# A change to a kernel

A Trainium2 kernel in raw Bass. Each change is traced through the code before it is run; then its result is given, and at the end why.

## The inputs

From the reference program:

~~~python
kernel_name = 'mk_sandwich_d1_jaxref_r8_8c529c'
~~~

The reference program's inputs, by name, type and shape:

~~~text
L0_attn_queries: float32 [8, 512, 128]
L0_attn_keys: float32 [1, 512, 128]
L0_attn_values: float32 [1, 512, 128]
L0_attn_Wq_w: float32 [128, 128]
L0_attn_Wq_b: float32 [128]
L0_attn_Wk_w: float32 [128, 128]
L0_attn_Wk_b: float32 [128]
L0_attn_Wv_w: float32 [128, 128]
L0_attn_Wv_b: float32 [128]
L0_ffn_in_proj_w: float32 [384, 128]
L0_ffn_in_proj_b: float32 [384]
L0_ffn_out_proj_w: float32 [128, 128]
L0_ffn_out_proj_b: float32 [128]
L0_ffn_ln1_g: float32 [128]
L0_ffn_ln1_b: float32 [128]
L0_ffn_ln2_g: float32 [128]
L0_ffn_ln2_b: float32 [128]
L0_ffn_wg: float32 [128, 8]
L0_ffn_w1: float32 [8, 128, 512]
L0_ffn_b1: float32 [8, 512]
L0_ffn_w2: float32 [8, 512, 128]
L0_ffn_b2: float32 [8, 128]
~~~

## The kernel

This version passes the check below. Parts that the changes do not touch are left out, as marked.

~~~python
import math
import numpy as np
P = 128
D = 128
B = 8
S = 512
G = S // P
# ... lines 8 to 13 stand in the diff
QB = 4
NQ = NH * B // QB
TC = S // P
PARTS = 3
PRODUCTS = [(0, 0), (1, 0), (2, 0), (0, 1), (1, 1), (0, 2)]
# ... lines 19 to 24 left out
QPG = 2
# ... lines 26 to 30 left out
        self.engine, self.sem, self.passed, self.base, self.n = engine, sem, passed, 0, 0
    def done(self, ins):
        ins.then_inc(self.sem, 1)
        self.n += 1
        return ins
    def wait(self):
        if isinstance(self.base, int):
            self.engine.wait_ge(self.sem, self.base + self.n)
        else:
            hold(self.engine, self.sem, self.base + self.n, self.passed)
    def enter(self, i, per):
        self.fixed, self.per, self.base, self.n = self.base + self.n, per, i * per + (self.base + self.n), 0
    def leave(self, times):
        assert self.n == self.per, (self.n, self.per)
        self.base, self.n = self.fixed + times * self.per, 0
def build(nc, x, keys, values, wq, bq, wk, bk, wv, bv, win, bin_, wout, bout,
# ... lines 47 to 52 left out
    ADD, SUB, MUL, MAX = ALU.add, ALU.subtract, ALU.mult, ALU.max
    with ExitStack() as ctx:
        def sb(name, shape, dt=F32):
            return ctx.enter_context(nc.sbuf_tensor(name, shape, dt))
        def sem(name):
            return ctx.enter_context(nc.semaphore(name))
        q_dram = nc.dram_tensor("q_parts_dram", (PARTS, P, B * S), BF16, kind="Internal").ap()
        k_dram = nc.dram_tensor("k_rows_dram", (NH, KROWS, S), BF16, kind="Internal").ap()
        a_dram = nc.dram_tensor("attended_dram", (B, NH, DH + 1, S), F32, kind="Internal").ap()
        inv_dram = nc.dram_tensor("inverses_dram", (NH // G, S // D, B, D), F32, kind="Internal").ap()
        ps = ctx.enter_context(nc.psum_tensor("ps", [P, 8, 512], F32))
        X = sb("X", [P, G, B, D])
        XN = sb("XN", [P, G, B, D])
        w_in = sb("w_in", [P, 7, D])
        wT = sb("wT", [P, 7, D])
        bias_col = sb("bias_col", [P, 6])
        bv_row = sb("bv_row", [P, D])
        rows = sb("rows", [P, 5, D])
        wg_sb = sb("wg_sb", [P, E])
        w1T = sb("w1T", [P, 2, FC, D])
# ... lines 73 to 79 stand in the diff
        ident16 = sb("ident16", [P, P], BF16)
        upper = sb("upper", [P, P], BF16)
        all_ones = sb("all_ones", [P, P], BF16)
        same_row = sb("same_row", [P, P])
        first_e = sb("first_e", [P, T * E])
        first_t = sb("first_t", [P, T * E])
        space1, space2, space3 = sb("space1", [P, 4096]), sb("space2", [P, 6144]), sb("space3", [P, 4096])
        space4, space5, space6 = sb("space4", [P, 4096]), sb("space5", [P, 4096]), sb("space6", [P, 4096])
        space7, space8 = sb("space7", [P, 2048]), sb("space8", [P, 2048])
        def view(space, lo, dims, dt=F32, parts=P):
            n = int(np.prod(dims))
            words = n if dt == F32 else n // 2
            v = space[0:parts, lo:lo + words]
            if dt != F32:
                v = v.bitcast(dt)
            names = "abcd"[:len(dims)]
            if len(dims) == 1:
                return v
            return v.rearrange(f"p ({' '.join(names)}) -> p {' '.join(names)}", **dict(zip(names[1:], dims[1:])))
        featT = view(space1, 0, [B, S])
        INV = view(space1, 3072, [B, D])
        YT = view(space1, 0, [G, B, P])
        YT_tiles = view(space1, 0, [G, NT, B, 16])
        q_parts = view(space2, 0, [PARTS, B * S], BF16)
# ... lines 104 to 113 stand in the diff
        v_heads = view(space5, 2048, [TC, NH, 32])
        OT = view(space5, 0, [G, B, P])
        kv_in = view(space6, 0, [2, TC, D])
        kvT = view(space6, 1024, [2, S])
        k_rest = view(space6, 2048, [2, S])
        k_parts = view(space6, 3072, [PARTS, S], BF16)
# ... lines 120 to 128 stand in the diff
        den_sb = sb("den_sb", [P, D])
        st6p = sb("st6p", [P, B, 6])
# ... lines 131 to 139 left out
        st6 = sb("st6", [P, B, 6])
        small = sb("small", [P, 5, B])
        SC = sb("SC", [P, 2 * G, 16, B])
        PC = sb("PC", [P, 2 * G, 16, B])
        mx, sm2 = sb("mx", [P, 2 * G, 16]), sb("sm2", [P, 2 * G, 16])
# ... lines 145 to 163 stand in the diff
        s_ql = [sem(f"stack_loaded{j}") for j in range(4)]
        s_full, s_free = sem("rows_scored"), sem("rows_reduced")
        s_split, s_shift = sem("max_split"), sem("shift_loaded")
        s_sc, s_pr = sem("columns_scored"), sem("probs_ready")
        s_v = sem("v_head_ready")
        s_pv, s_pve = sem("pv_ready"), sem("pv_evacuated")
        s_ast = [sem("attended_stored0"), sem("attended_stored1")]
# ... lines 171 to 179 stand in the diff
        (s_ex, s_ext, s_et, s_av, s_ot) = (sem(n) for n in
            ("probs2_spread", "probs2_turned", "probs2T_copied", "attended2_ready", "attended2_copied"))
        (s_op, s_n3, s_y1, s_lg, s_oh, s_ge, s_cnt, s_gate) = (sem(n) for n in
            ("out_projected", "norm3_done", "y1_ready", "logits_ready", "expert_masks_ready", "gate_exp_done",
             "tokens_counted", "weights_ready"))
        (s_xp, s_we, s_moe, s_n4, s_aff, s_n5, s_y2, s_out) = (sem(n) for n in
# ... lines 186 to 196 stand in the diff
            mean, diff, var, inv = (small[:, j, :] for j in range(4))
            ch.done(dve.tensor_tensor(mean, me, mo, ADD))
            ch.done(dve.tensor_tensor(diff, me, mo, SUB))
            ch.done(dve.tensor_tensor(var, m2e, m2o, ADD))
            ch.wait()
            ch.done(dve.scalar_tensor_tensor(small[:, 4, :], diff, D / 4.0, diff, MUL, MUL))
            ch.done(dve.tensor_scalar(mean, mean, 0.5, None, MUL))
            ch.wait()
            ch.done(dve.tensor_tensor(var, var, small[:, 4, :], ADD))
            ch.wait()
            dve.tensor_scalar(var, var, 1.0 / D, EPS, MUL, ADD).then_inc(s_var, 1)
            dve.wait_ge(s_sd, k + 1)
# ... lines 209 to 216 stand in the diff
            act.activation(small[:, 2, :], small[:, 2, :], ACT.Sqrt).then_inc(s_sd, 1)
        def project_q(act, b):
# ... lines 219 to 232 stand in the diff
            sp.wait_ge(s_out, 16 * G)
        def pool_norm(pool, ch, src, dst):
# ... lines 235 to 266 left out
        def pool_input(pool, ch, g):
# ... lines 268 to 270 left out
            pool.tensor_tensor(XN[:, g], A[:, g], bcast(rows[:, 4, :], B), ADD).then_inc(s_r3, 1)
# ... lines 272 to 274 left out
        def dve_statistics(dve, ready, g, src):
            hold(dve, ready, g + 1, s_passed_dve)
            for b in range(B):
# ... lines 278 to 285 stand in the diff
                if not isinstance(g, int):
                    hold(pool, s_ext, 2 * q - 2, s_passed_pool)
                for h in range(NH2):
                    pool.tensor_tensor(
                        EX[:, half, 4 * h:4 * h + 4, :].rearrange("p t (m n) -> p t m n", n=16),
                        PC[:, q, 4 * h:4 * h + 4, :].rearrange("p t (m o) -> p t m o", o=1).broadcast_to([P, 4, B, 16]),
                        same_row[:].rearrange("p (o m n) -> p o m n", o=1, n=16).broadcast_to([P, 4, B, 16]),
# ... lines 293 to 305 stand in the diff
            with pool.Fori(0, G) as g:
                hold(pool, s_n3, g + 1, s_passed_pool)
# ... lines 308 to 310 left out
                pool.tensor_tensor(A[:, g], A[:, g], bcast(rows[:, 1, :], B), ADD).then_inc(s_y1, 1)
# ... lines 312 to 335 left out
        def back_end_pe(pe):
# ... lines 337 to 340 left out
            def project(g):
# ... lines 342 to 344 left out
                for j, first in ((3, 6), (4, 4)):
                    for half in range(2):
                        mm = pe.matmul(ps[:, first + half, :], wT[:, j, :], same(YT[:, g])[:, half * 512:half * 512 + 512],
                                       start=True, stop=True)
                    mm.then_inc(s_pj, 1)
                pe.wait_ge(s_qkv, 3 * g + 1)
                for t in range(NT):
                    mm = pe.matmul(ps[:, 6 + t // 4, (t % 4) * P:(t % 4 + 1) * P], YT[:, g, t, :],
# ... lines 353 to 386 stand in the diff
                    pe.wait_ge(s_msk, q)
                for t in range(4):
                    for h in range(NH2):
                        rows_h = slice(HD2 * h, HD2 * h + HD2)
# ... lines 391 to 401 stand in the diff
                if q + 1 < 2 * G:
                    scores2(q + 1)
                for pair in range(2):
# ... lines 405 to 407 left out
                    for k in range(8):
                        mm = pe.transpose(ps[:, 4 + 2 * pair + k // 4, (k % 4) * P:(k % 4 + 1) * P],
# ... lines 410 to 431 left out
            for g in range(G):
                pe.wait_ge(s_yt, 2 * G + 2 * g + 2)
                for b in range(B):
                    col = (g * B + b) * E
                    mm = pe.matmul(ps[:, 0, col:col + E], YT[:, g, b, :], wg_sb[:], start=True, stop=True)
            mm.then_inc(s_lg, 1)
# ... lines 438 to 444 stand in the diff
                    pe.wait_ge(s_gate, 1)
                if t >= 4:
                    pe.wait_ge(s_we, t - 3)
                for half in range(2):
                    pe.matmul(ps[:, bank + half, :], ones_stack[:], c_stack[:, half * 512:half * 512 + 512],
                              start=True, stop=False)
                    mm = pe.matmul(ps[:, bank + half, :], YT[:, t // B, t % B, :],
# ... lines 452 to 454 left out
        def back_end_act(act):
            def project(g):
                act.wait_ge(s_t, g + 1)
                for half in range(2):
                    act.copy(YT_tiles[:, g, :, 4 * half:4 * half + 4, :].rearrange("p t b n -> p b t n"),
                             ps[:, 4 + half, :].rearrange("p (b t n) -> p b t n", b=4, n=16)).then_inc(s_yt, 1)
                for j, dst, first in ((0, QF, 6), (1, KF, 4)):
                    act.wait_ge(s_pj, 3 * g + j + 1)
                    act.activation(same(dst[:, g % 2]), ps[:, first:first + 2, :].rearrange("p a b -> p (a b)"),
                                   ACT.Identity, bias=bias_col[:, 3 + j:4 + j]).then_inc(s_qkv, 1)
                act.wait_ge(s_pj, 3 * g + 3)
# ... lines 466 to 478 stand in the diff
                               ACT.Exp, scale=1.0 / math.sqrt(HD2)).then_inc(s_e2, 1)
            softmax_exp(0)
            for q in range(2 * G):
                g, half = q // QPG, q % QPG
# ... lines 483 to 498 left out
            for g in range(G):
                act.wait_ge(s_t, G + g + 1)
                for half in range(2):
                    act.copy(same(YT[:, g, 4 * half:4 * half + 4]), ps[:, 2 * g + half, :]).then_inc(s_yt, 1)
            act.wait_ge(s_oh, 1)
            act.activation(gexp[:], lsub[:], ACT.Exp).then_inc(s_ge, 1)
# ... lines 505 to 513 stand in the diff
                                  bcast(same_row[:], 16), MUL).then_inc(s_msk, 1)
                hold(dve, s_msk, q + 1, s_passed_dve)
                ch.done(dve.tensor_reduce(SC[:, q], SM[:].rearrange("p a (m n) -> p a m n", n=16), AX.X, ADD))
# ... lines 517 to 521 left out
            def normalise(q):
# ... lines 523 to 527 left out
                dve.tensor_tensor(PC[:, q], PC[:, q], sm2[:, q].rearrange("p (a o) -> p a o", o=1).broadcast_to([P, 16, B]),
                                  MUL).then_inc(s_soft, 1)
# ... lines 530 to 534 left out
            for g in range(G):
# ... lines 536 to 542 stand in the diff
            ch.done(dve.tensor_reduce(lmax[:], L, AX.X, MAX))
            ch.wait()
            ch.done(dve.tensor_tensor(lsub[:].rearrange("p (t e) -> p t e", e=E), L, over_e(lmax), SUB))
# ... lines 546 to 577 left out
            for t in range(T):
# ... lines 579 to 582 left out
                dve.tensor_tensor(SE[:, t % 4], ps[:, bank:bank + 2, :].rearrange("p a (e d) -> p (a e) d", d=D),
                                  weight[:, t * E:(t + 1) * E].rearrange("p (e o) -> p e o", o=1).broadcast_to([P, E, D]),
                                  MUL).then_inc(s_we, 1)
# ... lines 586 to 619 stand in the diff
                r = 0
                for n in (3, 2, 1):
                    src = q_dram[0:n, bass_ds(lo, DH), qs]
                    sp.dma_start(q_stack[r * DH:(r + n) * DH, buf, :], src).then_inc(s_ql[buf], 16)
                    r += n
                src = k_dram[bass_ds(head, 1), :, :].rearrange("o r t -> (o r) t")
                sp.dma_start(k_plain[0:KROWS, buf, :], src).then_inc(s_ql[buf], 16)
                sp.dma_start(k_shift[0:KROWS, buf, :], src).then_inc(s_ql[buf], 16)
# ... lines 628 to 634 left out
            def load_attended(g):
                for par in range(2):
                    sp.wait_ge(s_ast[par], 64 * 4 * (g + 1))
                for h in range(NH // G):
# ... lines 639 to 642 left out
                    sp.dma_start(den_sb[32 * h:32 * h + 32], den.rearrange("b h o (j f) -> (h o j) b f", f=D)).then_inc(s_dl, 16)
# ... lines 644 to 646 left out
            def load_inverses(g):
                sp.wait_ge(s_rs, 16 * (g + 1))
# ... lines 649 to 657 stand in the diff
                kappa = 4 * i + kk
                if not last or kk == 0:
                    if not (isinstance(i, int) and kappa == 0):
# ... lines 661 to 680 left out
            group(G - 1)
# ... lines 682 to 693 stand in the diff
            ch = Chain(pool, s_pc, s_passed_pool)
            ch.done(pool.memset(ident[:], 0.0))
# ... lines 696 to 701 left out
            ch.done(pool.affine_select(out=ident[:], in_=ident[:], compare_op=ALU.not_equal, fill=1.0, base=0,
                                       pattern=[[-1, P]], channel_multiplier=1))
            pool.affine_select(out=upper[:], in_=upper[:], compare_op=ALU.is_ge, fill=0.0, base=0,
# ... lines 705 to 714 stand in the diff
            pool.memset(q_stack, 0.0).then_inc(s_const, 1)
# ... lines 716 to 718 left out
            ch.done(pool.affine_select(out=k_shift[:], in_=k_shift[:], compare_op=ALU.is_gt, fill=-1.0, base=SHIFT_ROW,
                                       pattern=[[0, 4], [0, S]], channel_multiplier=-1))
# ... lines 721 to 724 left out
            def split_max(count, par):
# ... lines 726 to 732 left out
                ch.wait()
# ... lines 734 to 739 stand in the diff
            pool.memset(first_e[:].rearrange("p (t e) -> p t e", e=E)[:, :, 0:1], 0.0).then_inc(s_const, 1)
            pool.memset(first_t[:].rearrange("p (e t) -> p e t", t=T)[:, :, 0:1], 0.0).then_inc(s_const, 1)
            pool.wait_ge(s_vb, TC)
# ... lines 743 to 748 stand in the diff
                if kk % 2 == 0 and not (last and kk == 2):
                    if not (isinstance(i, int) and 4 * i + kk == 0):
                        hold(pool, s_pv, 4 * i + kk, s_passed_pool)
# ... lines 752 to 775 left out
        PV = 7
        @block.tensor
        def _(pe):
# ... lines 779 to 790 stand in the diff
            pe.matmul(ps[:, 4, :], wT[:, 1, :], kvT[:, 0, :], start=True, stop=True).then_inc(s_kp, 1)
            for c in range(TC):
# ... lines 793 to 809 stand in the diff
                for j in range(2):
                    lo = bb * S + (2 * pair + j) * P
                    mm = pe.matmul(ring(n)[:, j, :], q_stack[:, quad_buf, lo:lo + P], k_plain[:, quad_buf, :],
                                   start=True, stop=True)
                mm.then_inc(s_full, 1)
# ... lines 815 to 824 left out
            def multiply_v(par, head_par, tc):
                for bb in range(QB):
                    mm = pe.matmul(ps[32 * bb:32 * bb + 32, PV, :], v_head[:, head_par, tc, :],
                                   probs[:, par, bb, :], start=(tc == 0), stop=(tc == TC - 1))
                if tc == TC - 1:
                    mm.then_inc(s_pv, 1)
            pe.wait_ge(s_ql[0], 80)
            pe.wait_ge(s_qe, B)
            n = 0
            for bb in range(QB):
# ... lines 835 to 840 stand in the diff
                    score_rows(n, 1, bb, pair, n - 1)
                    n += 1
                if bb == 0:
                    turn_max(n, 0, n - 1, 1)
# ... lines 845 to 850 stand in the diff
                n0 = 17 + 9 * kk
# ... lines 852 to 888 left out
        def _(act):
            w_row = [wq, wk, wv]
            for j in range(3):
                act.dma_start(w_in[:, j, :], w_row[j]).then_inc(s_w, 16)
            act.dma_start(kv_in[:, 0], keys.rearrange("o (c p) f -> p (o c) f", p=P)).then_inc(s_kv, 16)
# ... lines 894 to 923 stand in the diff
                    act.activation(probs[:, par, bb, :], ps[:, col_bank((u + bb) % 64), :], ACT.Exp,
# ... lines 925 to 942 left out
            back_end_act(act)
# ... lines 944 to 952 stand in the diff
            ch.done(dve.tensor_tensor(k_rest[:, 1], k_rest[:, 0], k_parts[:, 0], SUB))
            ch.wait()
            ch.done(dve.tensor_copy(k_parts[:, 1], k_rest[:, 1]))
# ... lines 956 to 962 stand in the diff
            dve.wait_ge(s_vset, 2)
# ... lines 964 to 973 stand in the diff
                ch.wait()
# ... lines 975 to 980 stand in the diff
                dve.tensor_reduce(row_max[:, par, c:c + 2], ring(n), AX.X, MAX).then_inc(s_free, 1)
            def copy_turned(n, par, waits):
                dve.wait_ge(s_full, waits)
                src = ps[0:PARTS * QB * TC, 2 * (n % 2), 0:P // 2].bitcast(BF16)
                dve.tensor_copy(max_turned[:, par, :], src).then_inc(s_free, 1)
            n = 0
            for bb in range(QB):
# ... lines 988 to 993 stand in the diff
                    n += 1
# ... lines 995 to 1047 left out
~~~

## The check

Each version is built for the chip and then run in the instruction-level simulator with its race detector on. The run must end, and the outputs must be finite and agree with the reference within bounds. A version can fail by a data race, a semaphore race, a deadlock, NaN or inf, wrong values, a read of memory that it has not written, or a refusal by the build. The simulator fills memory that was never written with NaN and refuses most reads of bytes that still belong to an earlier tile.

## Change 1, to the kernel above

~~~diff
--- before.py
+++ after.py
@@ -8,6 +8,7 @@
 NH, DH = 16, 8
 NH2, HD2 = 4, 32
 E, FF = 8, 512
+E2 = E // 2
 FC = FF // P
 CAP = B * S // E
 T = G * B
@@ -73,7 +74,11 @@
         b1_sb = sb("b1_sb", [E, FF])
         b1T = sb("b1T", [P, FC, E])
         W = sb("W", [P, E, D])
-        c_parts = sb("c_parts", [1, PARTS, E * D], BF16)
+        cT = sb("cT", [P, E])
+        b2_sb = sb("b2_sb", [E, D])
+        c_row = sb("c_row", [E, D])
+        c_rest = sb("c_rest", [E, D])
+        c_parts = sb("c_parts", [E, PARTS, D], BF16)
         c_stack = sb("c_stack", [KPAD, E * D], BF16)
         ones_stack = sb("ones_stack", [KPAD, P], BF16)
         ident = sb("ident", [P, P])
@@ -104,10 +109,10 @@
         QF, KF, VT = (view(space2, k * 2 * B * P, [2, NT, P]) for k in range(3))
         SE = view(space2, 0, [4, E, D])
         q_stack = view(space3, 0, [4, QB * S], BF16, KPAD)
-        w1_sb = view(space3, 0, [E, FF])
         EX = view(space3, 0, [QPG, 16, P])
+        w1_sb = view(space4, 0, [E2, FF])
+        w2_sb = view(space4, E2 * FF, [E2, FC, D])
         probs = view(space4, 0, [2, QB, S])
-        w2_sb = view(space4, 0, [E, FC, D])
         ET = view(space4, 0, [QPG, 16, P])
         qf = view(space5, 0, [2, S])
         rest = view(space5, 1024, [2, S])
@@ -120,9 +125,6 @@
         A = view(space6, 0, [G, B, D])
         k_plain = view(space7, 0, [4, S], BF16, KPAD)
         k_shift = view(space7, 1024, [4, S], BF16, KPAD)
-        b2_sb = view(space7, 0, [E * D], F32, 1)
-        c_row = view(space7, 1024, [E * D], F32, 1)
-        c_rest = b2_sb
         SM = view(space8, 0, [16, P])
         lsub, gexp, eq, cum, place = (view(space8, k * T * E, [T * E]) for k in range(5))
         tot, incl = (view(space8, k * T * E, [E, B, G]) for k in (5, 6))
@@ -145,19 +147,20 @@
         lmax, gate = sb("lmax", [P, T]), sb("gate", [P, T])
         weight = sb("weight", [P, T * E])
         mask1 = sb("mask1", [P, T * E], BF16)
-        s_x = [sem(f"x_loaded{g}") for g in range(G)]
-        s_kv, s_w, s_b, s_w1, s_w2, s_bc = sem("kv_loaded"), sem("w_loaded"), sem("b_loaded"), sem("w1_loaded"), sem("w2_loaded"), sem("rows_loaded")
-        s_b2 = sem("b2_loaded")
+        s_x = [sem(f"x_loaded{u}") for u in range(4)]
+        s_kv, s_w, s_b, s_w1, s_w2, s_bc = (sem(n) for n in
+            ("kv_loaded", "w_loaded", "b_loaded", "w1_loaded", "w2_loaded", "bv_row_loaded"))
+        s_bin, s_b1, s_b2, s_rows = sem("in_proj_b_loaded"), sem("b1_loaded"), sem("b2_loaded"), sem("rows_loaded")
         s_passed_pool, s_passed_dve, s_passed_pe = sem("passed_pool"), sem("passed_dve"), sem("passed_pe")
         s_const = sem("constants_set")
-        s_pc, s_dc, s_ac = sem("pool_chain"), sem("dve_chain"), sem("act_chain")
+        s_pc, s_dc = sem("pool_chain"), sem("dve_chain")
         s_wt, s_wtc = sem("w_turned"), sem("wT_copied")
         s_kvt, s_kvtc = sem("kv_turned"), sem("kvT_copied")
         s_kp, s_kpe = sem("k_projected"), sem("k_evacuated")
         s_vp, s_vpe = sem("v_projected"), sem("v_evacuated")
         s_ks, s_kst = sem("k_split"), sem("k_stored")
         s_xn, s_xt, s_xtc = sem("x_normed"), sem("x_turned"), sem("xT_copied")
-        s_qp, s_qe, s_qs, s_qst = sem("q_projected"), sem("q_evacuated"), sem("q_split"), sem("q_stored")
+        s_qp, s_qe, s_qs, s_qst = sem("q_projected"), sem("q_evacuated"), sem("q_split"), [sem("q_stored0"), sem("q_stored1")]
         s_var, s_sd = sem("variance_ready"), sem("deviation_ready")
         s_vb = sem("v_biased")
         s_vset = sem("v_heads_set")
@@ -171,9 +174,10 @@
         (s_al, s_dl, s_rc, s_rs, s_rb, s_r1, s_st, s_r2, s_n2, s_r3) = (sem(n) for n in
             ("attended_loaded", "denominators_loaded", "inverses_ready", "inverses_stored", "inverses_loaded",
              "residual1_added", "statistics_ready", "residual2_added", "encoder_input_ready", "out_bias_added"))
-        (s_b1t, s_b1c, s_w1t, s_w1c, s_W, s_Wc) = (sem(n) for n in
+        (s_b1t, s_b1c, s_w1t, s_w1c, s_wu, s_Wc) = (sem(n) for n in
             ("b1_turned", "b1T_copied", "w1_turned", "w1T_copied", "w12_multiplied", "W_copied"))
-        (s_csum, s_csplit, s_cl) = (sem(n) for n in ("c_row_ready", "c_split", "c_loaded"))
+        (s_cT, s_ct, s_csum, s_csplit, s_cl) = (sem(n) for n in
+            ("cT_copied", "c_turned", "c_row_ready", "c_split", "c_loaded"))
         (s_t, s_yt, s_pj, s_qkv) = (sem(n) for n in ("tokens_turned", "tokensT_copied", "qkv_projected", "qkv_copied"))
         (s_s2, s_msk, s_sub, s_e2, s_soft) = (sem(n) for n in
             ("scores2_ready", "scores2_masked", "scores2_less_max", "exp2_done", "softmax2_done"))
@@ -186,11 +190,12 @@
             ("experts_done", "experts_weighed", "experts_summed", "norm4_done", "affine2_done", "norm5_done",
              "output_ready", "output_stored"))
         same = lambda t: t.rearrange("p a b -> p (a b)")
+        UNITS = [[(g, b) for g in gs for b in bs] for bs in (range(0, QB), range(QB, B)) for gs in (range(0, 2), range(2, 4))]
         x_tok = x.rearrange("b (g p) f -> g p b f", p=P)
         out_tok = out.rearrange("b (g p) f -> g p b f", p=P)
         def norm(dve, ch, k, src, dst):
             for b in range(B):
-                ins = dve.bn_stats(st6[:, b, :], src[:, b, :])
+                ins = dve.bn_stats(st6[:, b, :], src(b))
             ch.done(ins)
             ch.wait()
             me, m2e, mo, m2o = (st6[:, :, j] for j in (1, 2, 4, 5))
@@ -209,8 +214,10 @@
             ch.done(dve.reciprocal(inv, var))
             ch.wait()
             for b in range(B):
-                ins = dve.tensor_scalar(dst[:, b, :], src[:, b, :], small[:, 0, b:b + 1], small[:, 3, b:b + 1], SUB, MUL)
+                ins = dve.tensor_scalar(dst(b), src(b), small[:, 0, b:b + 1], small[:, 3, b:b + 1], SUB, MUL)
             return ins
+        def tiles(t, g):
+            return lambda b: t[:, g, b, :]
         NORM = 8
         def root(act, k):
             act.wait_ge(s_var, k + 1)
@@ -219,14 +226,60 @@
             act.wait_ge(s_qp, b + 1)
             if b >= 2:
                 act.wait_ge(s_qs, b - 1)
-            act.activation(qf[:, b % 2], ps[:, b, :], ACT.Relu, bias=bias_col[:, 0:1]).then_inc(s_ac, 1)
-            act.activation(q_parts[:, 0, b * S:(b + 1) * S], ps[:, b, :], ACT.Relu,
+            act.activation(qf[:, b % 2], ps[:, b % QB, :], ACT.Relu, bias=bias_col[:, 0:1])
+            act.activation(q_parts[:, 0, b * S:(b + 1) * S], ps[:, b % QB, :], ACT.Relu,
                            bias=bias_col[:, 0:1]).then_inc(s_qe, 1)
+        W1T_BANK, W_BANK, C_BANK = 6, 5, 4
+        def turn_b1(pe):
+            for c in range(FC):
+                mm = pe.transpose(ps[:, C_BANK, c * E:(c + 1) * E], b1_sb[:, c * P:(c + 1) * P], ident[0:E, 0:E])
+            mm.then_inc(s_b1t, 1)
+        def fold_weights(pe, r):
+            pe.wait_ge(s_w1, 16 * (r + 1))
+            pe.wait_ge(s_w2, 16 * (r + 1))
+            def turn_w1(e):
+                if e >= 2:
+                    pe.wait_ge(s_w1c, e - 1)
+                for c in range(FC):
+                    mm = pe.transpose(ps[:, W1T_BANK + e % 2, c * P:(c + 1) * P],
+                                      w1_sb[:, e % E2, c * P:(c + 1) * P], ident[:])
+                mm.then_inc(s_w1t, 1)
+            turn_w1(E2 * r)
+            pe.wait_ge(s_b1c, 1)
+            if r:
+                pe.wait_ge(s_Wc, r)
+            for j in range(E2):
+                e = E2 * r + j
+                if j + 1 < E2:
+                    turn_w1(e + 1)
+                for c in range(FC):
+                    pe.matmul(ps[:, C_BANK, 64 + e:64 + e + 1], w2_sb[:, j, c, :], b1T[:, c, e:e + 1],
+                              start=(c == 0), stop=(c == FC - 1))
+                pe.wait_ge(s_w1c, e + 1)
+                for c in range(FC):
+                    mm = pe.matmul(ps[:, W_BANK, j * D:(j + 1) * D], w1T[:, e % 2, c, :], w2_sb[:, j, c, :],
+                                   start=(c == 0), stop=(c == FC - 1))
+                mm.then_inc(s_wu, 1)
+        def turn_c(pe):
+            pe.wait_ge(s_cT, 1)
+            pe.transpose(ps[0:E, C_BANK, 128:128 + P], cT[:], ident[:]).then_inc(s_ct, 1)
+        def copy_weights(act, r):
+            if r == 0:
+                act.wait_ge(s_b1t, 1)
+                act.copy(b1T[:].rearrange("p c e -> p (c e)"), ps[:, C_BANK, 0:FC * E]).then_inc(s_b1c, 1)
+            for e in range(E2 * r, E2 * r + E2):
+                act.wait_ge(s_w1t, e + 1)
+                if e >= 2:
+                    act.wait_ge(s_wu, e - 1)
+                act.copy(w1T[:, e % 2], ps[:, W1T_BANK + e % 2, :]).then_inc(s_w1c, 1)
+        def copy_folded(act, r):
+            act.wait_ge(s_wu, E2 * (r + 1))
+            act.copy(W[:, E2 * r:E2 * r + E2].rearrange("p e d -> p (e d)"), ps[:, W_BANK, :]).then_inc(s_Wc, 1)
+            if r == 1:
+                act.copy(cT[:], ps[:, C_BANK, 64:64 + E]).then_inc(s_cT, 1)
         def bcast(row, k):
             return row.rearrange("p (o f) -> p o f", o=1).broadcast_to([P, k, D])
         def back_end_sp(sp):
-            sp.wait_ge(s_csplit, 1)
-            sp.dma_start(c_stack[0:PARTS, :], c_parts[0:1, :, :]).then_inc(s_cl, 16)
             for g in range(G):
                 sp.wait_ge(s_y2, g + 1)
                 sp.dma_start(out_tok[g], A[:, g]).then_inc(s_out, 16)
@@ -278,8 +331,6 @@
                 ins = dve.bn_stats(st6p[:, b, :], src[:, g, b, :])
             ins.then_inc(s_st, 1)
         def back_end_pool(pool, ch):
-            pool.wait_ge(s_W, 1)
-            pool.wait_ge(s_csum, 1)
             def spread(g, half):
                 q = QPG * g + half
                 hold(pool, s_soft, q + 1, s_passed_pool)
@@ -293,13 +344,6 @@
                         MUL).then_inc(s_ex, 1)
             for half in range(QPG):
                 spread(0, half)
-            ch.done(pool.tensor_copy(c_parts[:, 0], c_row))
-            ch.wait()
-            ch.done(pool.tensor_tensor(c_rest, c_row, c_parts[:, 0], SUB))
-            ch.wait()
-            ch.done(pool.tensor_copy(c_parts[:, 1], c_rest))
-            ch.wait()
-            pool.tensor_tensor(c_parts[:, 2], c_rest, c_parts[:, 1], SUB).then_inc(s_csplit, 1)
             with pool.Fori(1, G) as g:
                 for half in range(QPG):
                     spread(g, half)
@@ -353,34 +397,6 @@
                                    wT[:, 5, :], start=True, stop=True)
                 mm.then_inc(s_pj, 1)
                 pe.wait_ge(s_qkv, 3 * g + 3)
-            def weights():
-                for c in range(FC):
-                    mm = pe.transpose(ps[:, 6, c * E:(c + 1) * E], b1_sb[:, c * P:(c + 1) * P], ident[0:E, 0:E])
-                mm.then_inc(s_b1t, 1)
-                pe.wait_ge(s_w1, 16)
-                pe.wait_ge(s_w2, 16)
-                def turn_w1(e):
-                    if e >= 2:
-                        pe.wait_ge(s_w1c, e - 1)
-                    for c in range(FC):
-                        mm = pe.transpose(ps[:, e % 2, c * P:(c + 1) * P], w1_sb[:, e, c * P:(c + 1) * P], ident[:])
-                    mm.then_inc(s_w1t, 1)
-                turn_w1(0)
-                pe.wait_ge(s_b1c, 1)
-                for e in range(E):
-                    if e + 1 < E:
-                        turn_w1(e + 1)
-                    pe.wait_ge(s_w1c, e + 1)
-                    lo = (e % 4) * D
-                    for c in range(FC):
-                        pe.matmul(ps[:, 2 + e // 4, lo:lo + D], w1T[:, e % 2, c, :], w2_sb[:, e, c, :],
-                                  start=(c == 0), stop=(c == FC - 1))
-                    for c in range(FC):
-                        mm = pe.matmul(ps[0:1, 4 + e // 4, lo:lo + D], b1T[:, c, e:e + 1], w2_sb[:, e, c, :],
-                                       start=(c == 0), stop=(c == FC - 1))
-                mm.then_inc(s_W, 1)
-                pe.wait_ge(s_Wc, 1)
-                pe.wait_ge(s_csum, 1)
             def scores2(q):
                 g, half = q // QPG, q % QPG
                 if q >= 1:
@@ -391,11 +407,11 @@
                         mm = pe.matmul(ps[:, h, t * P:(t + 1) * P], QF[rows_h, g % 2, 4 * half + t, :],
                                        KF[rows_h, g % 2, 4 * half + t, :], start=True, stop=True)
                 mm.then_inc(s_s2, 1)
+            pe.wait_ge(s_rows, 16 * 6)
             pe.wait_ge(s_pve, NQ)
             pe.wait_ge(s_pr, NQ * 16)
             project(0)
             project(1)
-            weights()
             scores2(0)
             for q in range(2 * G):
                 g, half = q // QPG, q % QPG
@@ -438,7 +454,7 @@
             pe.wait_ge(s_oh, 1)
             pe.matmul(ps[:, 1, 0:T * E], upper[:], mask1[:], start=True, stop=True)
             pe.matmul(ps[:, 2, 0:T * E], all_ones[:], mask1[:], start=True, stop=True).then_inc(s_cnt, 1)
-            pe.wait_ge(s_cl, 16)
+            pe.wait_ge(s_cl, 16 * PARTS)
             for t in range(T):
                 bank = 2 * ((t + 2) % 4)
                 if t == 2:
@@ -466,13 +482,6 @@
                 act.copy(same(VT[:, g % 2]), ps[:, 6:8, :].rearrange("p a b -> p (a b)")).then_inc(s_qkv, 1)
             project(0)
             project(1)
-            act.wait_ge(s_b1t, 1)
-            act.copy(b1T[:].rearrange("p c e -> p (c e)"), ps[:, 6, 0:FC * E]).then_inc(s_b1c, 1)
-            for e in range(E):
-                act.wait_ge(s_w1t, e + 1)
-                act.copy(w1T[:, e % 2], ps[:, e % 2, :]).then_inc(s_w1c, 1)
-            act.wait_ge(s_W, 1)
-            act.copy(W[:].rearrange("p e d -> p (e d)"), ps[:, 2:4, :].rearrange("p a b -> p (a b)")).then_inc(s_Wc, 1)
             def softmax_exp(q):
                 act.wait_ge(s_sub, q + 1)
                 act.activation(PC[:, q].rearrange("p a b -> p (a b)"), SC[:, q].rearrange("p a b -> p (a b)"),
@@ -505,9 +514,6 @@
             with act.Fori(2 * G, 4 * G) as k:
                 root(act, k)
         def back_end_dve(dve, ch):
-            dve.wait_ge(s_W, 1)
-            dve.wait_ge(s_b2, 16)
-            dve.tensor_tensor(c_row, ps[0:1, 4:6, :].rearrange("p a b -> p (a b)"), b2_sb, ADD).then_inc(s_csum, 1)
             def compact(q):
                 hold(dve, s_s2, q + 1, s_passed_dve)
                 dve.tensor_tensor(SM[:], ps[:, 0:4, :].rearrange("p a (t f) -> p (a t) f", f=P),
@@ -536,7 +542,7 @@
                 dve.wait_ge(s_op, g + 1)
                 ch.done(dve.tensor_tensor(same(A[:, g]), ps[:, 2 * g:2 * g + 2, :].rearrange("p a b -> p (a b)"), same(XN[:, g]), ADD))
                 ch.wait()
-                norm(dve, ch, g + 1 * G, A[:, g], A[:, g]).then_inc(s_n3, 1)
+                norm(dve, ch, g + 1 * G, tiles(A, g), tiles(A, g)).then_inc(s_n3, 1)
             dve.wait_ge(s_lg, 1)
             L = ps[:, 0, 0:T * E].rearrange("p (t e) -> p t e", e=E)
             over_e = lambda v: v[:].rearrange("p (t o) -> p t o", o=1).broadcast_to([P, T, E])
@@ -586,34 +592,42 @@
             with dve.Fori(0, G) as g:
                 ch.enter(g, NORM)
                 dve.wait_ge(s_moe, B * g + B)
-                norm(dve, ch, g + 2 * G, A[:, g], A[:, g]).then_inc(s_n4, 1)
+                norm(dve, ch, g + 2 * G, tiles(A, g), tiles(A, g)).then_inc(s_n4, 1)
             ch.leave(G)
             with dve.Fori(0, G) as g:
                 ch.enter(g, NORM)
                 dve.wait_ge(s_aff, g + 1)
-                norm(dve, ch, g + 3 * G, A[:, g], A[:, g]).then_inc(s_n5, 1)
+                norm(dve, ch, g + 3 * G, tiles(A, g), tiles(A, g)).then_inc(s_n5, 1)
             ch.leave(G)
         block = ctx.enter_context(nc.Block())
         @block.sync
         def _(sp):
-            for g in range(G):
-                sp.dma_start(X[:, g], x_tok[g]).then_inc(s_x[g], 16)
-            sp.dma_start(bias_col[:, 0:1], bq.rearrange("(p o) -> p o", o=1)).then_inc(s_b, 16)
-            sp.dma_start(bias_col[:, 1:2], bk.rearrange("(p o) -> p o", o=1)).then_inc(s_b, 16)
-            sp.dma_start(bias_col[:, 2:3], bv.rearrange("(p o) -> p o", o=1)).then_inc(s_b, 16)
+            for u, unit in enumerate(UNITS):
+                for g, b in (unit[0], unit[QB]):
+                    sp.dma_start(X[:, g, b:b + QB], x_tok[g][:, b:b + QB]).then_inc(s_x[u], 16)
+            for j, row in enumerate((bq, bk, bv)):
+                sp.dma_start(bias_col[:, j:j + 1], row.rearrange("(p o) -> p o", o=1)).then_inc(s_b, 16)
+            sp.dma_start(bv_row[:], bv.rearrange("(o f) -> o f", o=1).broadcast_to([P, D])).then_inc(s_bc, 16)
+            def load_weights(r):
+                es = slice(E2 * r, E2 * r + E2)
+                sp.dma_start(w1_sb, w1[es].rearrange("e p f -> p e f")).then_inc(s_w1, 16)
+                sp.dma_start(w2_sb, w2[es].rearrange("e (c p) d -> p e c d", p=P)).then_inc(s_w2, 16)
+            sp.dma_start(b1_sb[:], b1).then_inc(s_b1, 16)
+            load_weights(0)
             for j in range(3):
-                sp.dma_start(bias_col[:, 3 + j:4 + j], bin_[j * P:(j + 1) * P].rearrange("(p o) -> p o", o=1)).then_inc(s_b, 16)
+                sp.dma_start(bias_col[:, 3 + j:4 + j], bin_[j * P:(j + 1) * P].rearrange("(p o) -> p o", o=1)).then_inc(s_bin, 16)
             sp.wait_ge(s_ks, 1)
             for r, (_, part) in enumerate(PRODUCTS):
                 sp.dma_start(k_dram[:, r * DH:(r + 1) * DH, :].rearrange("h d t -> h d t"),
                              k_parts[:, part, :]).then_inc(s_kst, 16)
-            for half in range(2):
+            sp.dma_start(b2_sb[:], b2).then_inc(s_b2, 16)
+            for j, r in enumerate((ln1g, ln1b, ln2g, ln2b, bout)):
+                sp.dma_start(rows[:, j, :], r.rearrange("(o f) -> o f", o=1).broadcast_to([P, D])).then_inc(s_rows, 16)
+            sp.dma_start(wg_sb[:], wg).then_inc(s_rows, 16)
+            def store_q(half):
                 sp.wait_ge(s_qs, QB * (half + 1))
                 cols = slice(half * QB * S, (half + 1) * QB * S)
-                sp.dma_start(q_dram[:, :, cols].rearrange("r p s -> p r s"), q_parts[:, :, cols]).then_inc(s_qst, 16)
-            sp.wait_ge(s_kst, 16 * len(PRODUCTS))
-            sp.wait_ge(s_qst, 32)
-            sp.wait_ge(s_qp, B)
+                sp.dma_start(q_dram[:, :, cols].rearrange("r p s -> p r s"), q_parts[:, :, cols]).then_inc(s_qst[half], 16)
             def load_stack(head, half, buf):
                 lo = head * DH
                 qs = slice(half * QB * S, (half + 1) * QB * S)
@@ -649,9 +663,21 @@
                 for h in range(NH // G):
                     src = inv_dram[h:h + 1].rearrange("o j b f -> o j (b f)").broadcast_to([DH, S // D, B * D])
                     sp.dma_start(same(INV[32 * h:32 * h + 32]), src).then_inc(s_rb, 16)
+            store_q(0)
+            sp.wait_ge(s_kst, 16 * len(PRODUCTS))
             sp.wait_ge(s_const, 8)
-            for kappa in range(3):
-                load_stack(kappa // 2, kappa % 2, kappa)
+            sp.wait_ge(s_qst[0], 16)
+            load_stack(0, 0, 0)
+            load_stack(1, 0, 2)
+            store_q(1)
+            sp.wait_ge(s_wu, E2)
+            load_weights(1)
+            sp.wait_ge(s_qst[1], 16)
+            load_stack(0, 1, 1)
+            sp.wait_ge(s_csplit, 1)
+            for r in range(PARTS):
+                sp.dma_start(c_stack[r:r + 1, :].rearrange("o (e d) -> o e d", d=D),
+                             c_parts[:, r:r + 1, :].rearrange("e o d -> e (o d)")).then_inc(s_cl, 16)
             sp.wait_ge(s_free, 8 + 3)
             load_shift(0, 0)
             def slot(i, kk, last):
@@ -682,12 +708,8 @@
             sp.wait_ge(s_pve, NQ)
             store_attended(NH - 1, 1, 1)
             load_attended(G - 1)
-            sp.dma_start(w1_sb, w1.rearrange("e p f -> p e f")).then_inc(s_w1, 16)
             store_inverses(G - 1)
             load_inverses(G - 1)
-            sp.wait_ge(s_pv, NQ)
-            sp.dma_start(w2_sb, w2.rearrange("e (c p) d -> p e c d", p=P)).then_inc(s_w2, 16)
-            sp.dma_start(b2_sb, b2.rearrange("(o e) d -> o (e d)", o=1)).then_inc(s_b2, 16)
             back_end_sp(sp)
         @block.gpsimd
         def _(pool):
@@ -705,10 +727,6 @@
                                pattern=[[1, P]], channel_multiplier=-1).then_inc(s_const, 1)
             ch.wait()
             pool.tensor_copy(ident16[:], ident[:]).then_inc(s_const, 1)
-            for m in range(-7, 8):
-                ch.done(pool.affine_select(out=same_row[:], in_=same_row[:], compare_op=ALU.not_equal, fill=1.0,
-                                           base=16 * m, pattern=[[-1, P]], channel_multiplier=1))
-                ch.wait()
             pool.memset(v_heads[:], 0.0).then_inc(s_vset, 1)
             pool.wait_ge(s_vset, 1)
             pool.memset(v_heads[:, :, :, DH:DH + 1], 1.0).then_inc(s_vset, 1)
@@ -734,6 +752,10 @@
                 pool.tensor_tensor(parts[:, 2], r, parts[:, 1], SUB).then_inc(s_split, 1)
             def pick_v(head, par):
                 pool.tensor_copy(v_head[:, par], v_heads[:, :, head, :]).then_inc(s_v, 1)
+            for m in range(-7, 8):
+                ch.done(pool.affine_select(out=same_row[:], in_=same_row[:], compare_op=ALU.not_equal, fill=1.0,
+                                           base=16 * m, pattern=[[-1, P]], channel_multiplier=1))
+                ch.wait()
             ch.done(pool.memset(first_e[:], 1.0))
             ch.done(pool.memset(first_t[:], 1.0))
             ch.wait()
@@ -743,6 +765,15 @@
             pool.wait_ge(s_vset, 2)
             pick_v(0, 0)
             split_max(8, 0)
+            pool.wait_ge(s_rows, 16 * 6)
+            pool.wait_ge(s_csum, 1)
+            ch.done(pool.tensor_copy(c_parts[:, 0], c_row[:]))
+            ch.wait()
+            ch.done(pool.tensor_tensor(c_rest[:], c_row[:], c_parts[:, 0], SUB))
+            ch.wait()
+            ch.done(pool.tensor_copy(c_parts[:, 1], c_rest[:]))
+            ch.wait()
+            pool.tensor_tensor(c_parts[:, 2], c_rest[:], c_parts[:, 1], SUB).then_inc(s_csplit, 1)
             def slot(i, kk, last):
                 if not last or kk < 3:
                     split_max(36 * i + 9 * (kk + 1) + 8, (kk + 1) % 2)
@@ -779,12 +810,12 @@
             pe.wait_ge(s_const, 4)
             pe.wait_ge(s_w, 16 * 5)
             for j in range(7):
-                mm = pe.transpose(ps[:, j // 4, (j % 4) * P:(j % 4 + 1) * P], w_in[:, j, :], ident[:])
+                mm = pe.transpose(ps[:, 4 + j // 4, (j % 4) * P:(j % 4 + 1) * P], w_in[:, j, :], ident[:])
             mm.then_inc(s_wt, 1)
             pe.wait_ge(s_kv, 32)
             for a in range(2):
                 for c in range(TC):
-                    mm = pe.transpose(ps[:, 2 + a, c * P:(c + 1) * P], kv_in[:, a, c, :], ident[:])
+                    mm = pe.transpose(ps[:, 6 + a, c * P:(c + 1) * P], kv_in[:, a, c, :], ident[:])
             mm.then_inc(s_kvt, 1)
             pe.wait_ge(s_wtc, 1)
             pe.wait_ge(s_kvtc, 1)
@@ -793,17 +824,27 @@
                 mm = pe.matmul(ps[:, 5, c * P:(c + 1) * P], kvT[:, 1, c * P:(c + 1) * P], wT[:, 2, :],
                                start=True, stop=True)
             mm.then_inc(s_vp, 1)
-            for g in range(G):
-                pe.wait_ge(s_xn, g + 1)
-                if g == 0:
-                    pe.wait_ge(s_kpe, 1)
-                    pe.wait_ge(s_vpe, 1)
-                for b in range(B):
-                    mm = pe.transpose(ps[:, b, g * P:(g + 1) * P], XN[:, g, b, :], ident[:])
+            def turn_unit(u):
+                pe.wait_ge(s_xn, u + 1)
+                for g, b in UNITS[u]:
+                    mm = pe.transpose(ps[:, b % QB, g * P:(g + 1) * P], XN[:, g, b, :], ident[:])
                 mm.then_inc(s_xt, 1)
-            for b in range(B):
-                pe.wait_ge(s_xtc, b + 1)
-                pe.matmul(ps[:, b, :], wT[:, 0, :], featT[:, b, :], start=True, stop=True).then_inc(s_qp, 1)
+            def project_half(half):
+                for b in range(QB * half, QB * half + QB):
+                    pe.wait_ge(s_xtc, b + 1)
+                    pe.matmul(ps[:, b % QB, :], wT[:, 0, :], featT[:, b, :], start=True, stop=True).then_inc(s_qp, 1)
+            turn_unit(0)
+            turn_unit(1)
+            project_half(0)
+            pe.wait_ge(s_kpe, 1)
+            pe.wait_ge(s_vpe, 1)
+            pe.wait_ge(s_b1, 16)
+            turn_b1(pe)
+            fold_weights(pe, 0)
+            pe.wait_ge(s_qe, QB)
+            turn_unit(2)
+            turn_unit(3)
+            project_half(1)
             def score_rows(n, quad_buf, bb, pair, waits):
                 if waits is not None:
                     pe.wait_ge(s_free, waits)
@@ -835,6 +876,8 @@
                 for pair in range(2):
                     score_rows(n, 0, bb, pair, n - 1 if n >= 2 else None)
                     n += 1
+            fold_weights(pe, 1)
+            turn_c(pe)
             pe.wait_ge(s_ql[1], 80)
             for bb in range(QB):
                 for pair in range(2):
@@ -845,6 +888,8 @@
                     n += 1
             assert n == 17
             pe.wait_ge(s_shift, 16)
+            pe.wait_ge(s_Wc, 2)
+            pe.wait_ge(s_csum, 1)
             for bb in range(QB):
                 score_columns(bb, 0, 0, bb, None if bb < 3 else 1)
             def slot(i, kk, last):
@@ -894,30 +939,34 @@
             act.dma_start(kv_in[:, 1], values.rearrange("o (c p) f -> p (o c) f", p=P)).then_inc(s_kv, 16)
             act.dma_start(w_in[:, 3:6, :], win.rearrange("(j p) f -> p j f", p=P)).then_inc(s_w, 16)
             act.dma_start(w_in[:, 6, :], wout).then_inc(s_w, 16)
-            act.dma_start(bv_row[:], bv.rearrange("(o f) -> o f", o=1).broadcast_to([P, D])).then_inc(s_bc, 16)
-            for j, r in enumerate((ln1g, ln1b, ln2g, ln2b, bout)):
-                act.dma_start(rows[:, j, :], r.rearrange("(o f) -> o f", o=1).broadcast_to([P, D])).then_inc(s_bc, 16)
-            act.dma_start(wg_sb[:], wg).then_inc(s_bc, 16)
-            act.dma_start(b1_sb[:], b1).then_inc(s_bc, 16)
             root(act, 0)
-            root(act, 1)
             act.wait_ge(s_wt, 1)
             act.copy(wT[:].rearrange("p j f -> p (j f)"),
-                     ps[:, 0:2, :].rearrange("p a b -> p (a b)")[:, 0:7 * P]).then_inc(s_wtc, 1)
+                     ps[:, 4:6, :].rearrange("p a b -> p (a b)")[:, 0:7 * P]).then_inc(s_wtc, 1)
             act.wait_ge(s_kvt, 1)
-            act.copy(kvT, ps[:, 2:4, :]).then_inc(s_kvtc, 1)
-            act.wait_ge(s_b, 96)
+            act.copy(kvT, ps[:, 6:8, :]).then_inc(s_kvtc, 1)
+            root(act, 1)
+            act.wait_ge(s_b, 16 * 3)
             act.wait_ge(s_kp, 1)
             act.activation(k_rest[:, 0], ps[:, 4, :], ACT.Relu, bias=bias_col[:, 1:2]).then_inc(s_kpe, 1)
-            root(act, 2)
+            def project_half(half):
+                act.wait_ge(s_xt, 2 * (half + 1))
+                for b in range(QB * half, QB * half + QB):
+                    act.copy(featT[:, b], ps[:, b % QB, :]).then_inc(s_xtc, 1)
+                    if b % QB in (1, 2):
+                        project_q(act, b - 1)
+                if half == 0:
+                    root(act, 2)
+                for b in range(QB * half + QB - 2, QB * half + QB):
+                    project_q(act, b)
+            project_half(0)
+            copy_weights(act, 0)
+            copy_folded(act, 0)
             root(act, 3)
-            for b in range(B):
-                if b == 0:
-                    act.wait_ge(s_xt, G)
-                act.copy(featT[:, b], ps[:, b, :]).then_inc(s_xtc, 1)
-                if b >= 1:
-                    project_q(act, b - 1)
-            project_q(act, B - 1)
+            project_half(1)
+            copy_weights(act, 1)
+            copy_folded(act, 1)
+            act.wait_ge(s_bin, 16 * 3)
             def exps(par, tc, u, waits):
                 for bb in range(QB):
                     act.wait_ge(s_sc, waits + bb + 1)
@@ -944,9 +993,12 @@
         @block.vector
         def _(dve):
             ch = Chain(dve, s_dc, s_passed_dve)
-            for g in range(2):
-                dve.wait_ge(s_x[g], 16)
-                norm(dve, ch, g, X[:, g], XN[:, g]).then_inc(s_xn, 1)
+            def norm_unit(u):
+                dve.wait_ge(s_x[u], 32)
+                at = lambda t: lambda j: t[:, UNITS[u][j][0], UNITS[u][j][1], :]
+                norm(dve, ch, u, at(X), at(XN)).then_inc(s_xn, 1)
+            norm_unit(0)
+            norm_unit(1)
             dve.wait_ge(s_kpe, 1)
             ch.done(dve.tensor_copy(k_parts[:, 0], k_rest[:, 0]))
             ch.wait()
@@ -956,7 +1008,7 @@
             ch.wait()
             dve.tensor_tensor(k_parts[:, 2], k_rest[:, 1], k_parts[:, 1], SUB).then_inc(s_ks, 1)
             dve.wait_ge(s_vp, 1)
-            dve.wait_ge(s_bc, 16 * 8)
+            dve.wait_ge(s_bc, 16)
             dve.tensor_tensor(v_tmp[:], ps[:, 5, :].rearrange("p (c f) -> p c f", c=TC),
                               bv_row[:].rearrange("p (o f) -> p o f", o=1).broadcast_to([P, TC, D]), ADD).then_inc(s_vpe, 1)
             dve.wait_ge(s_vpe, 1)
@@ -964,10 +1016,7 @@
             for c in range(TC):
                 dve.tensor_scalar(v_heads[:, c, :, 0:DH], v_tmp[:, c, :].rearrange("p (h d) -> p h d", d=DH),
                                   0.0, None, MAX).then_inc(s_vb, 1)
-            for g in range(2, G):
-                dve.wait_ge(s_x[g], 16)
-                norm(dve, ch, g, X[:, g], XN[:, g]).then_inc(s_xn, 1)
-            for b in range(B):
+            def split_q(b):
                 cols = slice(b * S, (b + 1) * S)
                 dve.wait_ge(s_qe, b + 1)
                 ch.done(dve.tensor_tensor(rest[:, b % 2], qf[:, b % 2], q_parts[:, 0, cols], SUB))
@@ -975,6 +1024,12 @@
                 ch.done(dve.tensor_copy(q_parts[:, 1, cols], rest[:, b % 2]))
                 ch.wait()
                 dve.tensor_tensor(q_parts[:, 2, cols], rest[:, b % 2], q_parts[:, 1, cols], SUB).then_inc(s_qs, 1)
+            norm_unit(2)
+            for b in range(QB):
+                split_q(b)
+            norm_unit(3)
+            for b in range(QB, B):
+                split_q(b)
             def reduce_rows(n, par, bb, pair, waits):
                 dve.wait_ge(s_full, waits)
                 c = bb * TC + 2 * pair
@@ -988,6 +1043,9 @@
                 for pair in range(2):
                     reduce_rows(n, 0, bb, pair, n + 1)
                     n += 1
+            dve.wait_ge(s_ct, 1)
+            dve.wait_ge(s_b2, 16)
+            dve.tensor_tensor(c_row[:], ps[0:E, C_BANK, 128:128 + P], b2_sb[:], ADD).then_inc(s_csum, 1)
             for bb in range(QB):
                 for pair in range(2):
                     reduce_rows(n, 1, bb, pair, n + 1)
~~~

### Trace

1. The hunks in order.
- E2 = 4.
- c_parts becomes [8, 3, 128]. New cT, b2_sb, c_row and c_rest replace the space7 views.
- w1_sb and w2_sb become half-size views of space4.
- Semaphores: s_x per unit, s_bc split into s_bc, s_b1 and s_rows, s_b split into s_b and s_bin, s_qst a pair; s_wu, s_cT, s_ct new; s_W and s_ac gone.
- UNITS and norm by closures; project_q uses banks b % QB; the fold moves from back end to front end on banks 4 to 7.
- Back ends lose the weights work.
- SP is reordered: two weight rounds, q stores by half, c_stack loaded early as three row DMAs.
- Pool moves same_row and the c split; PE, ACT and DVE front ends are reordered.

2. Space. c_parts was 3 * 1024 bf16 = 6144 bytes per partition. The new tiles take 32 + 512 + 512 + 512 + 768 = 2336. The total falls. In space4, w1_sb is words 0 to 2047 (4 * 512) and w2_sb 2048 to 4095 (4 * 4 * 128), which fits 4096.

3. Units. UNITS[0] is g 0,1 with b 0..3, [1] is g 2,3 with b 0..3, [2] and [3] the same with b 4..7. unit[0] and unit[4] are the first b of each g, so two DMAs of four b's fill a unit, and `dve.wait_ge(s_x[u], 32)` needs both in full. Closure index j 0..7 matches the eight columns of st6 and small. `tiles(A, g)` gives A[:, g, b, :] with a loop variable, the indexing form that dve_statistics already has.

4. First PSUM use. The w transposes go to banks 4 and 5, kv to 6 and 7. The k product writes bank 4 and v bank 5 after `pe.wait_ge(s_wtc, 1)` and s_kvtc. Units 0 and 1 go to banks 0..3, untouched until then. For b = 0, ACT copies bank 0 to featT, s_xtc = 1, then PE overwrites bank 0 with q. For b = 4, the transposes overwrite bank 0 only after `pe.wait_ge(s_qe, QB)`, when project_q(3) has read its bank.

5. Is there a cycle ACT, DVE, PE in the first half? ACT does root(0), wT, kvT, root(1), k, copies 0 to 2 with project_q(0) and (1), neither waiting on s_qs, then copy 3 and root(2). DVE reaches norm_unit(2) after s_kpe, s_vp, s_bc and s_vset, none of which needs root(2). Then split_q(0) meets s_qs 1 for project_q(2), and split_q(1) s_qs 2 for project_q(3). norm_unit(3) needs root(3), which follows copy_folded(0); that needs PE fold 0, whose waits are s_b1c and s_w1c, raised by ACT in copy_weights(0) ahead of copy_folded(0), and s_kpe, s_vpe, s_b1, s_w1 and s_w2. SP issues those loads before its first wait. In the second half project_q(4) wants s_qs 3 and (7) wants 6: split_q(4), (5) supply the last two. No cycle.

6. qf lost its s_ac increment. Is DVE's read of it ordered? The next ACT instruction carries s_qe, and the Trainium skill's PSUM page says ScalarE's queue is strict FIFO. The removed increment has no printed wait. Reuse of qf[b % 2] still waits `s_qs, b - 1`, so split b-2 is done.

7. Fold round 0. turn_b1 writes bank 4 columns 0..31; bank 4 was read by ACT (s_kpe), bank 5 by DVE (s_vpe), both waited. ACT copies b1T, and PE waits s_b1c before writing bank 4 columns 64+e. For e = 0, bank 6 is copied at s_w1t 1 and the W product goes to bank 5 columns 0..127, s_wu = 1. For e = 2, the transpose waits s_w1c 1, and the copy into w1T[0] waits s_wu 1. For e = 3, columns 384..511, s_wu = 4. Each accumulation group runs its four matmuls without another in its bank: the c groups sit in bank 4 and the W groups in bank 5, so no `start` clears the bits of an open group.

8. Round 1. SP waits s_wu 4 before load_weights(1), so no PE read of round 0 remains; PE waits s_w1 32, met only by both loads, the second issued after the first was consumed. `pe.wait_ge(s_Wc, r)` keeps bank 5 until ACT copied it. For e = 7, w1_sb index 3, W slot 7, c column 71, s_wu = 8. ACT then copies bank 5 and columns 64..71 to cT; turn_c waits s_cT before writing bank 4 again.

9. Who next writes space4? probs, by ACT exps. ACT passed `s_wu, E2 * (r + 1)` = 8 in program order, so every PE read of w1_sb and w2_sb is complete. ET follows later.

10. Operands of the c path. lhsT w2_sb [128, 128] with rhs b1T [128, 1] gives [128, 1] fp32; cT [128, 8] transposed with ident gives [8, 128]. DVE adds one PSUM and one SBUF input, both from partition 0, after s_ct and s_b2. Pool touches only SBUF and waits s_csum, with ch waits between dependent steps, which the GPSIMD page asks for. c_parts row r goes to c_stack partition r in (e, d) order: dst [1, 8, 128], src [8, 128], 1024 elements each. The k_dram store likewise pairs a 3-D side with a 2-D SBUF side. PE waits 48, three DMAs in full.

11. Does SP's early wait on s_csplit close a loop? It needs Pool after split_max(8, 0), then s_csum, from DVE after eight reductions and s_ct, from PE after quad 0 and fold 1. Quad 0 needs s_ql[0] = 80 (five DMAs), issued before; fold 1 needs load_weights(1), issued before. PE's s_ql[1] needs load_stack(0, 1, 1), also before the s_csplit wait. Closed.

12. DRAM halves. load_stack(0,0,0) and (1,0,2) read columns 0..2047 after s_qst[0]; store_q(1) writes 2048..4095 meanwhile: disjoint bytes. load_stack(0,1,1) follows s_qst[1]. The removed `s_qp, B` wait: SP's s_qs 8 implies s_qe 8, which implies s_qp 8.

13. Banks 4 to 7 for columns and PV. col_bank is left out, but before the first score_columns PE waits `s_Wc, 2` and `s_csum, 1`; banks 6 and 7 were released by s_w1c 8. So every reader of banks 4 to 7 has finished. Quad 0's scores go through ring(n), also left out; copy_turned reads banks 0 or 2.

14. Waits that went with the removed back-end blocks. W is read after PE's s_Wc 2. scores2(0) follows project(1), which ends with `s_qkv, 3 * g + 3`. EX over q_stack rests on s_soft, which follows s_s2 and so all PE reads of q_stack. rows and wg_sb: Pool and PE each wait s_rows 96; bias_col 3..5: ACT waits s_bin 48. DVE reads bv_row after s_bc 16, now one DMA.

15. same_row moved later on Pool. Its memset is in left-out lines, ahead of it. Readers: Pool itself, and DVE's compact, ordered by the ch wait, then s_split from split_max, PE and s_s2. The block holds no s_const increment, so those counts keep their order.

16. The riskiest new access is w1_sb and w2_sb sharing space4 with probs, closed by `act.wait_ge(s_wu, E2 * (r + 1))` ahead of exps. Bank 4's reuse is closed by s_b1c, s_cT and s_csum. No fault was found in the printed lines; left-out lines naming an old semaphore remain a small doubt. The forecast is that the version builds, ends and agrees.

Verdict before the run: it passes the check (chance of passing: 84 in 100).

### Result

The version passed the check.

## Why change 1 passed

A near version failed with a semaphore race:

~~~text
SemaphoreRace: Activation (I-4195) waits for semaphore $106 b_loaded >= 48, which can be met by SP (I-60) (incremented it to 16), SP (I-61) (incremented it to 32), SP (I-62) (incremented it to 48) and also by SP (I-67) (incremented it to 64), SP (I-68) (incremented it to 80), SP (I-69) (incremented it to 96): on hardware the wait may pass after either.
~~~

From that version to this one:

~~~diff
--- before.py
+++ after.py
@@ -151,5 +151,5 @@
         s_kv, s_w, s_b, s_w1, s_w2, s_bc = (sem(n) for n in
             ("kv_loaded", "w_loaded", "b_loaded", "w1_loaded", "w2_loaded", "bv_row_loaded"))
-        s_b1, s_b2, s_rows = sem("b1_loaded"), sem("b2_loaded"), sem("rows_loaded")
+        s_bin, s_b1, s_b2, s_rows = sem("in_proj_b_loaded"), sem("b1_loaded"), sem("b2_loaded"), sem("rows_loaded")
         s_passed_pool, s_passed_dve, s_passed_pe = sem("passed_pool"), sem("passed_dve"), sem("passed_pe")
         s_const = sem("constants_set")
@@ -408,4 +408,5 @@
                                        KF[rows_h, g % 2, 4 * half + t, :], start=True, stop=True)
                 mm.then_inc(s_s2, 1)
+            pe.wait_ge(s_rows, 16 * 6)
             pe.wait_ge(s_pve, NQ)
             pe.wait_ge(s_pr, NQ * 16)
@@ -615,5 +616,5 @@
             load_weights(0)
             for j in range(3):
-                sp.dma_start(bias_col[:, 3 + j:4 + j], bin_[j * P:(j + 1) * P].rearrange("(p o) -> p o", o=1)).then_inc(s_b, 16)
+                sp.dma_start(bias_col[:, 3 + j:4 + j], bin_[j * P:(j + 1) * P].rearrange("(p o) -> p o", o=1)).then_inc(s_bin, 16)
             sp.wait_ge(s_ks, 1)
             for r, (_, part) in enumerate(PRODUCTS):
@@ -765,4 +766,5 @@
             pick_v(0, 0)
             split_max(8, 0)
+            pool.wait_ge(s_rows, 16 * 6)
             pool.wait_ge(s_csum, 1)
             ch.done(pool.tensor_copy(c_parts[:, 0], c_row[:]))
@@ -952,10 +954,12 @@
                 for b in range(QB * half, QB * half + QB):
                     act.copy(featT[:, b], ps[:, b % QB, :]).then_inc(s_xtc, 1)
-                    if b % QB:
+                    if b % QB in (1, 2):
                         project_q(act, b - 1)
-                project_q(act, QB * half + QB - 1)
+                if half == 0:
+                    root(act, 2)
+                for b in range(QB * half + QB - 2, QB * half + QB):
+                    project_q(act, b)
             project_half(0)
             copy_weights(act, 0)
-            root(act, 2)
             copy_folded(act, 0)
             root(act, 3)
@@ -963,5 +967,5 @@
             copy_weights(act, 1)
             copy_folded(act, 1)
-            act.wait_ge(s_b, 16 * 6)
+            act.wait_ge(s_bin, 16 * 3)
             def exps(par, tc, u, waits):
                 for bb in range(QB):
~~~

The place that the message names is the early wait for the first three bias columns. Before the change all six `bias_col` loads raised `s_b`, and ACT's `act.wait_ge(s_b, 96)` asked for the full 6 * 16, so nothing else could meet it.

The change lowers that wait to `act.wait_ge(s_b, 16 * 3)` so that the K activation need not wait for the `bin_` columns. It stays right because those three loads now do `.then_inc(s_bin, 16)`, and ACT takes `act.wait_ge(s_bin, 16 * 3)` later. Each wait is again the whole count of its semaphore.

The near version kept the `bin_` loads on `s_b`. Its message says that `b_loaded >= 48` can be met by I-60 to I-62 and also by I-67 to I-69.

The rule comes from the message, and the Trainium skill's DMA page supports it: when DMAs in flight share a semaphore, one's early engine completions can fill another's count. By that page the near version could read a stale bias on a chip; not run there.

The trace in hindsight. Step 10 overstates its source on the ch waits: it asks for a wait only where a different core wrote the partitions, and partitions 0 to 7 belong to one core. The deciding facts stand in step 14, which recounts `s_bin` 48, `s_rows` 96 and `s_bc` 16. The remaining `s_b` wait of 48 is only named as a split in step 1; the trace never sets it against the three DMAs left on `s_b`. Steps 13 and 15 leaned on left-out lines (`col_bank`, `ring`, the `same_row` memset), and step 6 took strict FIFO as enough to order the completion of two activations. The pass settles these for the simulator, along with the doubt about left-out lines that name an old semaphore, but not for the chip.

To carry over. When a change waits for only part of the DMAs that raise one semaphore, check that each increment the wait does not count is ordered after the wait or after the increments it counts, or that the later loads have their own semaphore.
